# A change to a kernel

A Trainium2 kernel in raw Bass. Each change is traced through the code before it is run; then its result is given, and at the end why.

## The inputs

From the reference program:

~~~python
kernel_name = 'mk_prb_d2_jaxref_r4_11d51d'
~~~

The reference program's inputs, by name, type and shape:

~~~text
L0_attn_x: float32 [4, 1024, 256]
L0_attn_Wq: float32 [256, 256]
L0_attn_Wk: float32 [256, 256]
L0_attn_Wv: float32 [256, 256]
L0_attn_Wfc: float32 [256, 256]
L0_attn_bfc: float32 [256]
L0_attn_gamma: float32 [256]
L0_attn_beta: float32 [256]
L0_ffn_W1: float32 [256, 1024]
L0_ffn_b1: float32 [1024]
L0_ffn_W2: float32 [1024, 256]
L0_ffn_b2: float32 [256]
L1_attn_ln1_w: float32 [256]
L1_attn_ln1_b: float32 [256]
L1_attn_Wqk: float32 [64, 256]
L1_attn_bqk: float32 [64]
L1_attn_Wv: float32 [512, 256]
L1_attn_bv: float32 [512]
L1_attn_Wg: float32 [512, 256]
L1_attn_bg: float32 [512]
L1_attn_Wo: float32 [256, 512]
L1_attn_bo: float32 [256]
L1_attn_ln2_w: float32 [256]
L1_attn_ln2_b: float32 [256]
L1_attn_gamma: float32 [4, 64]
L1_attn_beta: float32 [4, 64]
L1_attn_pos_emb: float32 [65]
L1_ffn_Wg: float32 [8, 256]
L1_ffn_W1: float32 [8, 512, 256]
L1_ffn_b1: float32 [8, 512]
L1_ffn_A1: float32 [8, 16, 256]
L1_ffn_B1: float32 [8, 512, 16]
L1_ffn_W2: float32 [8, 256, 512]
L1_ffn_b2: float32 [8, 256]
L1_ffn_A2: float32 [8, 16, 512]
L1_ffn_B2: float32 [8, 256, 16]
L1_ffn_W3: float32 [8, 512, 256]
L1_ffn_b3: float32 [8, 512]
L1_ffn_A3: float32 [8, 16, 256]
L1_ffn_B3: float32 [8, 512, 16]
~~~

## The kernel

This version passes the check below. Parts that the changes do not touch are left out, as marked.

~~~python
import math
import numpy as np
import concourse.bass as bass
from concourse import mybir
from contextlib import ExitStack
F32 = mybir.dt.float32
I32 = mybir.dt.int32
F32R = mybir.dt.float32r
ALU = mybir.AluOpType
ACT = mybir.ActivationFunctionType
AX = mybir.AxisListType
P = 128
BATCH, SEQ, DIM = 4, 1024, 256
TOKENS = BATCH * SEQ
TPB = SEQ // P
TILES = TOKENS // P
DC = DIM // P
INTER = 1024
IC = INTER // P
E, HID, R, TOPK = 8, 512, 16, 2
HC = HID // P
EXPERT = 3 * DC * HID
BIASES = 2 * HID + DIM
PIECE = 32
STACK = 3 * PIECE
LORA = HID + DIM
QK, H1, GROUP, MAXREL = 64, 512, 64, 32
EC = H1 // P
SLOTS_T = TOKENS * TOPK // P + E - 1
SLOTS = SLOTS_T * P
CLEAR = -(-SLOTS_T // (3 * E))
EPS = 1e-5
MASKED = -3.0e38
NB = BATCH // 2
GATED = 4
RINGS = 3
# ... lines 37 to 43 stand in the diff
        LT:4 W1:8 EP:7 AV:5 TP:6 S:7 W1:9 W1:10 FC:4 LT:5 W1:11 W1:12 AV:6 TP:7 EP:8 W1:13 W1:14 W1:15 FC:5 LT:6
        XT:0+ EP:9 AV:7 EP:10 XT:1+ FC:6 W2:4 LT:7 EP:11 W2:5 VV:0+ PT:0+ W2:6 PT:2+ EP:0+ XT:2+ FC:7 W2:7 XT:3+
        RT:0 VV:1+ EP:1+ S:0+ RL:0 S:1+ RT:1 PT:1+ VV:2+ TP:0+ PT:3+ RL:1 W1:0+ S:2+ RT:2 AV:0+ TP:1+ W1:1+ S:3+
        LT:0+ W1:2+ EP:2+ RL:2 W1:3+ AV:1+ TP:2+ VV:3+ EP:3+ S:4+ RT:3 FC:0+ W1:4+ LT:1+ W1:5+ AV:2+ TP:3+
    """,
    "scalar": """
        W1:5 TP:3 EL:3 W1:6 LT:2 EX:5 W1:7 TP:4 EL:4 LT:3 EL:5 TP:5 LT:4 EX:6 W1:8 TP:6 EL:6 EL:7 W1:9 W1:10 LT:5
        EX:7 W1:11 W1:12 TP:7 W1:13 W1:14 EL:8 LT:6 W1:15 XT:0+ EL:9 XT:1+ LT:7 VV:0+ GX:0- EL:10 PT:0+ EL:11
        PT:2+ XT:2+ XT:3+ RT:0 VV:1+ EL:0+ EX:0+ RT:1 PT:1+ TP:0+ VV:2+ PT:3+ EX:1+ W1:0+ EL:1+ RT:2 TP:1+ W1:1+
        EX:2+ W1:2+ LT:0+ EX:3+ TP:2+ W1:3+ VV:3+ RT:3 EL:2+ LT:1+ W1:4+ EX:4+
    """,
    "vector": """
        AV:2 W1:4 RL:3- W1:5 TP:3 S:5 FC:1 LT:2 EP:4 SA:2 W1:6 W1:7 TP:4 ST:0+ AV:3 SA:3 ST:1+ FC:2 S:6 EP:5 LT:3
        AV:4 W2:0 ST:2+ W2:1 TP:5 FC:3 W2:2 EP:6 ST:3+ VA:0+ LT:4 EP:7 W2:3 SA:4 AV:5 X1:0 TP:6 W1:8 S:7 SA:5
        FC:4 W1:9 LT:5 W1:10 NM:0+ W1:11 AV:6 W1:12 EP:8 TP:7 SA:6 W1:13 W1:14 FC:5 LT:6 EP:9 W1:15 TK:0- XT:0+
        AV:7 EP:10 X1:1 SA:7 FC:6 W2:4 XT:1+ LT:7 EP:11 NM:1+ W2:5 N1:0 VV:0+ PT:0+ N1:1 W2:6 EP:0+ PT:2+ XT:2+
# ... lines 60 to 98 left out
    at, out = 0, {}
# ... lines 100 to 103 left out
OF = (2, 3, 0, 1)
class Room:
    def __init__(self, nc, at, size):
        self.nc, self.at, self.end = nc, at, at + size
    def take(self, name, shape, dt=F32):
        got = self.nc.alloc_sbuf_tensor_at(name, shape, dt, offset=self.at)
        self.at += -(-4 * math.prod(shape[1:]) // 32) * 32
        assert self.at <= self.end, (name, self.at, self.end)
        return got
def build(nc, io, out):
    ctx = ExitStack()
    def sb(name, shape, dt=F32):
        return ctx.enter_context(nc.sbuf_tensor(name, shape, dt))
    def sem(name):
        return ctx.enter_context(nc.semaphore(name))
    with ctx:
# ... lines 120 to 122 left out
        keep = {
            "held": {e: sem(f"{e}_held") for e in ("tensor", "vector", "gpsimd")},
            "ident": sb("ident", [P, P]),
            "r2": sb("r2", [P, TILES]), "gates": sb("gates", [P, TOPK, TILES]),
            "rout": sb("router", [P, DC, E]), "idx": sb("idx", [P, TOPK, TILES]),
# ... lines 128 to 130 left out
        scr = {
            "x1": nc.dram_tensor("x1_scratch", [TOKENS, DIM], F32).ap(),
            "xn1": nc.dram_tensor("xn1_scratch", [TOKENS, TOPK, ROW], F32).ap(),
            "x2": nc.dram_tensor("x2_scratch", [TOKENS // 2, DIM], F32).ap(),
            "xs": nc.dram_tensor("slot_rows_scratch", [SLOTS, ROW], F32).ap(),
            "ys": nc.dram_tensor("slot_results_scratch", [SLOTS, DIM], F32).ap(),
            "experts": nc.dram_tensor("experts_scratch", [E, P, 2, EXPERT], F32).ap(),
# ... lines 138 to 147 left out
        dense, old = layer0(nc, io, keep, scr, psum, ctx)
# ... lines 149 to 152 left out
        first = attention(nc, io, keep, scr, psum, 0, out, ctx, dense)
        experts = moe(nc, io, keep, scr, psum, ctx, first)
        second = attention(nc, io, keep, scr, psum, 1, out, ctx, experts)
        with nc.Block() as block:
            def program(engine, handle):
                unit = [stage[engine](handle) for stage in (dense, first, experts, second)]
# ... lines 159 to 165 left out
def tile_rooms(nc, keep, old):
    a = Room(nc, *old["weights"])
    keep["gT"] = a.take("gT", [P, GATED, 512])
    keep["v"] = a.take("v1", [P, TPB, H1])
    keep["lkT"], keep["lkv"] = a.take("lkT", [P, TPB, P]), a.take("lkv", [P, H1])
    keep["att"], keep["attw"] = a.take("att", [P, TPB, P]), a.take("attw", [P, 2, 4, P])
    keep["ln2_w"], keep["ln2_b"] = a.take("ln2_w", [P, DIM]), a.take("ln2_b", [P, DIM])
    keep["y"] = a.take("y1", [P, 4, DIM])
    a = Room(nc, *old["columns"])
    keep["bias"], keep["slot"] = a.take("distance_bias", [P, P]), a.take("slot", [P, TOPK, TILES], I32)
    keep["tile_rank"] = a.take("tile_rank", [P, SLOTS_T], I32)
    keep["rank_expert"], keep["rank_end"] = a.take("rank_expert", [P, E], I32), a.take("rank_end", [P, E], I32)
    keep["sty"], keep["mvy"] = a.take("sty", [P, 2, 6]), a.take("mvy", [P, 4, 2])
    keep["vey"], keep["rsy"], keep["half"] = a.take("vey", [P, 4]), a.take("rsy", [P, 4]), a.take("half1", [P, 2])
    a = Room(nc, *old["pT"])
    chain = (a.at, 11 * 1024)
    keep["raw"] = {n: a.take(f"{n}_raw", [P, DC, w]) for n, w in WEIGHTS1}
    keep["spread"] = a.take("spread", [P, DC, P])
    keep["before"], keep["ones"] = a.take("before", [P, P]), a.take("ones", [P, P])
    keep["iota8"], keep["iotaT"] = a.take("iota8", [P, E]), a.take("iotaT", [P, SLOTS_T])
    keep["bv"], keep["bo"], keep["cols1"] = a.take("bv", [P, H1]), a.take("bo", [P, DIM]), a.take("cols1", [P, 18])
    a = Room(nc, *chain)
    for n in ("chosen1", "chosen2", "chosen", "tot", "within"):
        keep[n] = a.take(n, [P, TILES, E])
    keep["cum"] = a.take("cum", [P, 2, TILES, E])
    keep["te"], keep["ti"] = a.take("te", [P, 6, E]), a.take("ti", [P, 2, E], I32)
    keep["per_tile"] = a.take("per_tile", [P, SLOTS_T * E])
    keep["rank"], keep["chosen_by"] = a.take("rank", [P, 3, E]), a.take("chosen_by", [P, E, E])
    keep["last_rank"], keep["slotf"] = a.take("last_rank", [P, 1]), a.take("slotf", [P, TOPK, TILES])
    keep["tilef"] = a.take("tilef", [P, SLOTS_T])
    a = Room(nc, *chain)
    keep["expert_bias"] = a.take("expert_bias", [P, 2, BIASES])
    a = Room(nc, *old["v"])
    keep.update({n: a.take(n, [P, 2, DC, w], F32R) for n, w in WEIGHTS1})
    keep["wo1"] = a.take("wo1", [P, EC, DIM])
    keep["turn"] = Room(nc, *old["xp"]).take("turn", [P, 2, SEQ])
    keep["uT"] = Room(nc, *old["xnT"]).take("uT", [P, 2, DC, SEQ], F32R)
    a = Room(nc, *old["hT"])
    keep["offset"], keep["x"] = a.take("offset", [P, 2, SEQ]), a.take("x1b", [P, TPB, DIM])
    keep["headA"], keep["headB"] = a.take("headA", [P, SEQ]), a.take("headB", [P, SEQ])
    heads = a.at
    keep["q"], keep["r"] = a.take("q", [P, 2, 512]), a.take("r", [P, 2, 512])
# ... lines 208 to 214 stand in the diff
    a = Room(nc, at + ring - 1024, ring + 1024)
    keep["zx"], keep["x_second"] = a.take("first_half", [P, NB, TPB, DIM]), a.take("x_second", [P, TPB, DIM])
    a = Room(nc, *old["weights"])
    keep["gsT"], keep["xsT"] = a.take("gsT", [P, 2, 2, HC, P], F32R), a.take("xsT", [P, 2, 2, DC, P], F32R)
    for n in ("h1", "h3", "g"):
        keep[f"slots_{n}"] = a.take(f"slots_{n}", [P, 2, HID])
    keep["ys"] = a.take("ys_ring", [P, SENT, DIM])
def layer0(nc, io, keep, scr, psum, ctx):
    old = {}
    def sb(name, shape, dt=F32):
        return ctx.enter_context(nc.sbuf_tensor(name, shape, dt))
    def sem(name):
        return ctx.enter_context(nc.semaphore(name))
    def place():
        return -(-nc.sbuf_base // 32) * 32
    T_AT = {u: n for (stage, u), n in T_NUMBERS.items() if stage == 0}
# ... lines 231 to 266 left out
    raw = sb("raw", [P, 2, 2 * HID])
# ... lines 268 to 270 left out
    folds = sb("folded_matrix", [P, 2, 2 * HID], F32R)
# ... lines 272 to 285 left out
    zeros = sb("zeros", [P, ROW])
# ... lines 287 to 291 left out
    xrT = sb("xn1T", [P, 2, DC, P])
    logit = sb("logit", [P, TPB, E])
    top = sb("top", [P, TPB, 8])
    topi = sb("topi", [P, TPB, 8], mybir.dt.uint32)
    prob = xp
    xn = xp[:].rearrange("p a (t d) -> p (a t) d", d=DIM)
    w10 = xb[:, 1, :, :].rearrange("p t d -> p (t d)").rearrange("p (c n) -> p c n", c=DC)
    wv0, wfc0 = (raw[:, 1, k * HID:(k + 1) * HID].rearrange("p (c n) -> p c n", c=DC) for k in range(2))
    wqT, wkT = (fold[:, k, :].rearrange("p (c n) -> p c n", c=DC) for k in range(2))
    average = hid[:, 0, DC * P:(DC + 1) * P]
    beta_rows = hid[:, 0, 0:DC * P].rearrange("p (c n) -> p c n", c=DC)
    rows = hid[:, 1, :].rearrange("p (c n) -> p c n", c=2)
    attn_w_in, ffn_w_in, const_in = sem("attn_weights_in"), sem("ffn_weights_in"), sem("consts_in")
    x_in, x1_stored = sem("x_in"), [sem(f"x1_stored{h}") for h in range(2)]
    xn1_stored = [[sem(f"xn1_stored{i}_{h}") for h in range(2)] for i in range(2)]
    weights_in, lora_in = [sem(f"expert_weights_in{i}") for i in range(2)], sem("expert_lora_in")
# ... lines 308 to 314 stand in the diff
    p_step, p_held, v_held = sem("gpsimd_step"), keep["held"]["gpsimd"], keep["held"]["vector"]
    pre_done, wqk_high, wqk_split = sem("pre_products_done"), sem("wqk_high"), sem("wqk_split")
    attn_split, ffn_high, ffn_split = sem("attn_weights_split"), sem("ffn_weights_high"), sem("ffn_weights_split")
    beta_spread, half_ready = sem("beta_spread"), sem("half_ready")
    zeros_ready, cleared = sem("zeros_ready"), sem("slots_cleared")
    t_done, t_taken = keep["attention_signals"]["t_done"], keep["attention_signals"]["t_taken"]
    g_done = sem("product_done")
    g_taken = [sem(f"product_taken{i}") for i in range(len(G))]
    high_ready, hid_low = sem("high_ready"), sem("hidden_low_ready")
    s_done, max_ready, probs_ready = sem("scores_done"), sem("max_ready"), sem("probs_ready")
    var_ready, rstd_ready, xn_ready, bias_added = (sem("var_ready"), sem("rstd_ready"), sem("xn_ready"),
                                                   sem("bias_added"))
    avar_ready, arstd_ready = sem("attn_var_ready"), sem("attn_rstd_ready")
    var1_ready, rstd1_ready, xn1_ready = sem("var1_ready"), sem("rstd1_ready"), sem("xn1_ready")
    v_step, rinv_ready, stats1_ready = sem("vector_step"), sem("sum_inverted"), sem("stats1_ready")
    x_b = io["L0_attn_x"].rearrange("b (t p) d -> b p t d", p=P)
    x1_b = scr["x1"].rearrange("(b t p) d -> b p t d", p=P, t=TPB)
    xn1_b = scr["xn1"].rearrange("(b t p) k d -> b p t k d", p=P, t=TPB)
# ... lines 333 to 346 left out
    def tiles_of(b):
        return slice(TPB * OF[b], TPB * (OF[b] + 1))
    def fold_part(n, part):
        return folds[:, part, (n % 2) * 512:(n % 2 + 1) * 512]
    def sync(sp):
        sp.dma_start(xb[:, 0, :, :], x_b[OF[0]]).then_inc(x_in, 16)
# ... lines 353 to 358 left out
        sp.dma_start(rows[:, 0, :], io["L0_attn_bfc"].to_broadcast([P, DIM])).then_inc(const_in, 16)
        sp.dma_start(rows[:, 1, :], io["L0_ffn_b2"].to_broadcast([P, DIM])).then_inc(const_in, 16)
# ... lines 361 to 364 left out
        def unit(u):
            b, kind, n = u
            m = 6 * b + n
            if kind == "LX" and b:
                if b == 1:
                    sp.wait_ge(ffn_split, 2)
                else:
                    for h in range(2):
                        sp.wait_ge(xn1_stored[b % 2][h], 16 * TOPK * (b // 2))
                    sp.wait_ge(t_done, T_AT[(b - 2, "RT", TPB // 2 - 1)] + 1)
                sp.dma_start(xb[:, b % 2, :, :], x_b[OF[b]]).then_inc(x_in, 16)
            elif kind == "LW":
                if m == 1:
                    sp.wait_ge(attn_split, 4)
                elif m >= 2:
                    q = 2 * (m - 2) + 1
                    sp.wait_ge(*taken_g((q // 12, "EP", q % 12)))
                sp.dma_start(raw[:, m % 2, :], io["expert_weights"][m]).then_inc(weights_in[m % 2], 16)
            elif kind == "LL":
                if m:
                    sp.wait_ge(factors_ready, m)
                sp.dma_start(lora[0:STACK, :], io["expert_lora"][m]).then_inc(lora_in, 16)
            elif kind == "SM":
                at = 2 * HID * (m % 3)
                sp.wait_ge(matrix_ready, 2 * m + 2)
                sp.dma_start(scr["experts"][m // 3, :, :, at:at + 2 * HID], folds[:].bitcast(F32)).then_inc(matrix_out, 16)
# ... lines 391 to 396 stand in the diff
            elif kind == "SX":
                rows_of = slice(4 * n, 4 * n + 4)
                if b == BATCH - 1 and n:
                    sp.wait_ge(*taken_g((b, "W2", 5)))
                    sp.dma_start(x1_b[OF[b]][:, 4:6, :], xb[:, b % 2, 4:6, :]).then_inc(x1_ahead, 16)
                    rows_of = slice(6, 8)
                sp.wait_ge(*taken_g((b, "W2", 4 * n + 3)))
                sp.dma_start(x1_b[OF[b]][:, rows_of, :], xb[:, b % 2, rows_of, :]).then_inc(x1_stored[n], 16)
            elif kind == "SN":
                rows_of = slice(4 * n, 4 * n + 4)
                sp.wait_ge(xn1_ready, TPB * b + 4 * n + 4)
                for k in range(TOPK):
                    sp.dma_start(xn1_b[OF[b]][:, rows_of, k, 0:DIM], xb[:, b % 2, rows_of, :]).then_inc(xn1_stored[b % 2][n], 16)
# ... lines 410 to 416 stand in the diff
        tt = nc.gpsimd.tensor_tensor
        steps = [0]
        def own(ins):
            steps[0] += 1
            ins.then_inc(p_step, 1)
            hold(pool, p_held, p_step, steps[0])
        def factors(m):
            i, w = m % 2, HID if m % 3 == 2 else DIM
            high, low = slice(PIECE, 2 * PIECE), slice(2 * PIECE, STACK)
            hold(pool, p_held, lora_in, 16 * (m + 1))
            if m >= 2:
                pool.wait_ge(g_done, G_AT[((m - 2) // 6, "EP", 2 * ((m - 2) % 6) + 1)] + 1)
            own(nc.gpsimd.tensor_copy(loras[0:STACK, i, :], lora[0:STACK, :]))
            own(tt(loras[high, i, 0:w], lora[high, 0:w], loras[high, i, 0:w], ALU.subtract))
            own(tt(loras[low, i, w:], lora[low, w:], loras[low, i, w:], ALU.subtract))
            pool.sem_inc(factors_ready, 1)
        nc.gpsimd.memset(half[:], -0.5).then_inc(half_ready, 1)
        nc.gpsimd.memset(zeros[:], 0.0).then_inc(zeros_ready, 1)
        pool.wait_ge(half_ready, 1)
        def unit(u):
# ... lines 437 to 464 left out
            elif kind == "F1":
                pool.wait_ge(varn_ready, b + 1)
                tt(keep["r2"][:, tiles_of(b)], varn[:], half[:], ALU.pow).then_inc(r2_ready, 1)
        return unit
    def tensor(pe):
# ... lines 470 to 503 left out
        def unit(u):
# ... lines 505 to 596 left out
            elif kind == "EP":
# ... lines 598 to 603 left out
                else:
                    for h in range(2):
                        last = mm(o[:, h * DIM:(h + 1) * DIM],
                                  loras[0:STACK, j % 2, (2 * c + h) * P:(2 * c + h + 1) * P],
                                  loras[0:STACK, j % 2, HID:], start=True, stop=True)
# ... lines 609 to 627 left out
    def scalar(act):
# ... lines 629 to 642 left out
        def unit(u):
# ... lines 644 to 659 left out
            elif kind == "EX":
                act.wait_ge(max_ready, TPB * b + n + 1)
                nc.scalar.activation(prob[:, n % 2, 0:(n + 1) * P], s_bank(n)[:, 0:(n + 1) * P], ACT.Exp,
                                     bias=nmx[:, n % 2:n % 2 + 1],
# ... lines 664 to 671 left out
            elif kind == "W1":
                o, bias, q = g_of(u), cols[:, 4 + n % IC:5 + n % IC], 2 * IC * b + n
# ... lines 674 to 677 left out
                nc.scalar.activation(hT[:, 0, n % IC, :], o, ACT.Relu, bias=bias)
                nc.scalar.activation(hid[:, n % 2, :], o, ACT.Relu, bias=bias).then_inc(taken_g(u)[0], 1)
# ... lines 680 to 694 left out
    def vector(dve):
        tt, ts, stt = nc.vector.tensor_tensor, nc.vector.tensor_scalar, nc.vector.scalar_tensor_tensor
# ... lines 697 to 701 left out
        def prepare_weights():
            dve.wait_ge(const_in, 80)
            dve.wait_ge(attn_w_in, 48)
            for c in range(DC):
                last = ts(beta_rows[:, c, :], ident[:], 0.0, cols[:, 2 + c:3 + c], ALU.mult, ALU.add)
# ... lines 707 to 710 left out
            stt(out=flat[1], in0=G[0], scalar=1.0 / 16.0, in1=flat[0], op0=ALU.mult, op1=ALU.subtract
# ... lines 712 to 715 left out
            for c in range(DC):
                last = ts(wfc0[:, c, :], wfc0[:, c, :], cols[:, c:c + 1], None, ALU.mult)
# ... lines 718 to 735 left out
        def unit(u):
# ... lines 737 to 750 left out
            elif kind == "NM":
# ... lines 752 to 754 left out
                for t in range(4 * n, 4 * n + 4):
                    ts(xn[:, t, :], x[:, t, :], mv[:, t, 0:1], rs[:, t:t + 1], ALU.subtract, ALU.mult).then_inc(xn_ready, 1)
# ... lines 757 to 778 left out
            elif kind == "AV":
                o = g_full(u)
                dve.wait_ge(rinv_ready, TPB * b + n + 1)
                stt(out=res[:], in0=o[:, 0:DIM], scalar=rinv[:, n % 4:n % 4 + 1], in1=v32[:, n, :],
                    op0=ALU.mult, op1=ALU.add).then_inc(taken_g(u)[0], 1)
# ... lines 784 to 793 left out
            elif kind == "FC":
# ... lines 795 to 797 left out
                stt(out=x[:, n, :], in0=o[:, 0:DIM], scalar=rsa[:, n:n + 1], in1=x[:, n, :],
                    op0=ALU.mult, op1=ALU.add).then_inc(taken_g(u)[0], 1)
# ... lines 800 to 812 left out
            elif kind == "N1":
                if b == BATCH - 1 and n == 2:
                    hold(dve, v_held, x1_ahead, 16)
# ... lines 816 to 818 left out
                for t in (2 * n, 2 * n + 1):
                    ts(x[:, t, :], x[:, t, :], mv1[:, t, 0:1], rs1[:, t:t + 1], ALU.subtract, ALU.mult).then_inc(xn1_ready, 1)
            elif kind == "F1":
                if b:
                    dve.wait_ge(r2_ready, b)
                own(tt(varn[:], mv1[:, :, 1], rs1[:], ALU.mult))
                own(tt(varn[:], varn[:], rs1[:], ALU.mult))
# ... lines 826 to 848 left out
            elif kind == "TK":
                tiles = tiles_of(b)
                tt(diff[:], top[:, :, 0], top[:, :, 1], ALU.subtract).then_inc(diff_ready, 1)
                for k in range(TOPK):
# ... lines 853 to 855 left out
            elif kind == "TG":
                g0, g1 = (keep["gates"][:, k, tiles_of(b)] for k in range(TOPK))
                dve.wait_ge(ed_ready, b + 1)
                ts(g1, ed[:], 1.0, None, ALU.add).then_inc(g_step, 1)
                hold(dve, v_held, g_step, 2 * b + 1)
                nc.vector.reciprocal(g0, g1).then_inc(g_step, 1)
                hold(dve, v_held, g_step, 2 * b + 2)
                tt(g1, g0, ed[:], ALU.mult).then_inc(gates_ready, 1)
        return unit
    def stored(engine, b):
        for h in range(2):
            engine.wait_ge(xn1_stored[b % 2][h], 16 * TOPK * (b // 2 + 1))
    def x1_rows(engine, b):
        for h in range(2):
            engine.wait_ge(x1_stored[h], 16 * (b + 1))
        if b == BATCH - 1:
            engine.wait_ge(x1_ahead, 16)
    def bank_last(i):
        return max((u for u in G_AT if g_uses(u) and G_AT[u] % len(G) == i), key=lambda u: G_AT[u])
# ... lines 875 to 880 stand in the diff
            "rows_weighed": taken_g((last, "AV", TPB - 1)), "hidden_read": taken_g((last, "W2", TPB - 1)),
            "r2_ready": lambda b: (r2_ready, b + 1), "routed": lambda b: (t_done, T_AT[(b, "RT", TPB // 2 - 1)] + 1),
            "bank_last": bank_last, "bank_taken": lambda i: taken_g(bank_last(i))}, old
ATTENTION_UNITS = (
{
    "tensor": """
        UT:0 BP:0 BP:1 UT:1 UT:2 BP:2 UT:3 QK:0 QR:0 VV:0 VV:1 VV:2 QR:1 VV:3 CN:0 GA:0 VV:4 QK:1 VV:5 KT:0 GA:1
        VV:6 VV:7 GA:2 AT:0 GA:3 AT:1 KT:1 GA:4 LK:0 GA:5 OO:0 OO:1 OO:2 OO:3 GA:6 GA:7 UT:4 YY:0 UT:5 OO:4 VV:8
        YY:1 UT:6 VV:9 YY:2 OO:5 QR:2 VV:10 UT:7 QK:2 VV:11 YY:3 GA:8 OO:6 VV:12 OO:7 QR:3 QK:3 VV:13 YY:4 GA:9
        KT:2 VV:14 YY:5 VV:15 YY:6 YY:7 KT:3 AT:2 AT:3 LK:1 GA:10 GA:11 OO:8 OO:9 OO:10 GA:12 OO:11 GA:13 OO:12
        YY:8 YY:9 YY:10 GA:14 GA:15 OO:13 OO:14 OO:15 YY:11 YY:12 YY:13 YY:14 YY:15
    """,
    "scalar": """
        UR:0 WH:0 UT:0 WH:1 UR:1 OF:0 UR:2 UT:1 UR:3 UT:2 WH:2 UT:3 OF:1 QK:0 QR:0 VV:0 VV:1 GA:0 QR:1 QK:1 VV:2 GA:1 VV:3
        VV:4 KT:0 VV:5 VV:6 GA:2 UR:4 VV:7 KT:1 GA:3 LK:0 GA:4 GA:5 UR:5 GA:6 UT:4 GA:7 UR:6 UT:5 UR:7 UT:6 QK:2
# ... lines 896 to 898 left out
    "vector": """
        SD:0 UT:0 WL:0 FB:0 UT:1 FB:1 WL:1 FB:2 UT:2 UT:3 CH:0 OF:0 QC:0 VV:0 WL:2 RS:0 VV:1 OF:1 HA:0 VV:2 CH:1
# ... lines 901 to 972 left out
def experts_order(engine):
    def turn(j, units):
        return [(kind, j + ahead) for kind, ahead in units if j + ahead < SLOTS_T]
    if engine == "sync":
        first = [("ML", j) for j in range(ROUND)]
        return first + [u for j in range(SLOTS_T) for u in ([("MU", 0)] if j == 2 * ROUND else []) + [("MT", j)]]
# ... lines 979 to 987 left out
TURN = {
# ... lines 989 to 991 left out
    "scalar": """
        UR:0 WH:0 GX:0@2 EL:10@3 UT:0 EL:11@3 WH:1 RT:0@3 UR:1 RT:1@3 OF:0 RT:2@3 UR:2 RT:3@3 UT:1 UR:3 UT:2 WH:2
        UT:3 OF:1 QK:0 QR:0 GX:0@3
    """,
    "vector": """
        SD:0 UT:0 FC:7@3 W2:7@3 X1:3@3 N1:2@3 WL:0 N1:3@3 FB:0 RL:0@3 RL:1@3 UT:1 FB:1 RL:2@3 WL:1 FB:2 RL:3@3 UT:2
        UT:3 TK:0@3 CH:0 F1:0@3 OF:0 TG:0@2 QC:0 VV:0 WL:2 RS:0 VV:1 OF:1 TG:0@3
# ... lines 999 to 1004 left out
def turn_of_stage(engine, dense, units):
# ... lines 1006 to 1010 left out
    first = [u for u in dense if u not in order]
    rest = [u for u in units if u not in order]
    banks = [[u for u in p if u[0] == 0 and g_uses(u[1])] for p in (dense, first + order)]
# ... lines 1014 to 1038 left out
def load_rows(sp, keep, scr, what, half, b, to=None):
    at = BATCH // 2 * half + b
    if what == "u":
        rows, to = scr["xn1"].rearrange("(b t p) k d -> b p t k d", p=P, t=TPB)[at][:, :, 0, 0:DIM], keep["u"][:, b, :, :]
    else:
        rows = scr["x1"].rearrange("(b t p) d -> b p t d", p=P, t=TPB)[at]
    sp.dma_start(keep[what][:] if to is None else to, rows).then_inc(keep[f"{what}_in"], 16)
def attention(nc, io, keep, scr, psum, half, out, ctx, before):
    tag = f"_{half}"
    def sem(name):
        return ctx.enter_context(nc.semaphore(name + tag))
    dense = before
# ... lines 1051 to 1063 left out
    sty, mvy, vey, rsy, ring, zx = (keep[n] for n in ("sty", "mvy", "vey", "rsy", "ring", "zx"))
# ... lines 1065 to 1089 left out
    x2_b = scr["x2"].rearrange("(b t p) d -> b p t d", p=P, t=TPB)
    out_b = out.rearrange("b (t p) d -> b p t d", p=P)
    x1_b = scr["x1"].rearrange("(b t p) d -> b p t d", p=P, t=TPB)
# ... lines 1093 to 1112 left out
    def all_added(name, t):
        return added[name][t % 4], 16 * TOPK * (t // 4 + 1)
# ... lines 1115 to 1118 left out
    def sync(sp):
        def unit(un):
            kind, n = un
            if kind == "LC" and n == 0:
                sp.wait_ge(*dense["scores_done"])
# ... lines 1124 to 1126 left out
                sp.dma_start(bv[:], io["L1_attn_bv"].to_broadcast([P, H1])).then_inc(row_in, 16)
                sp.dma_start(keep["bo"][:], io["L1_attn_bo"].to_broadcast([P, DIM])).then_inc(row_in, 16)
                for name in ("before", "ones", "iota8", "iotaT"):
                    sp.dma_start(keep[name][:], io[name]).then_inc(keep["chain_in"], 16)
            elif kind == "LC" and n == 1:
                for read in dense["probs_turned"]:
                    sp.wait_ge(*read)
                sp.dma_start(turn[:], io["turn"]).then_inc(row_in, 16)
            elif kind == "LC" and n == 3:
                sp.wait_ge(*dense["rows_weighed"])
                sp.dma_start(wo1[:], io["L1_attn_Wo"].rearrange("(c p) n -> p c n", p=P)).then_inc(keep["late_in"], 16)
            elif kind == "LC" and n == 2:
                sp.wait_ge(*dense["columns_read"])
                sp.wait_ge(*dense["crow_read"])
                sp.dma_start(keep["bias"][:], io["distance_bias"]).then_inc(keep["late_in"], 16)
                sp.wait_ge(*dense["hidden_read"])
                sp.dma_start(keep["ln2_w"][:], io["L1_attn_ln2_w"].to_broadcast([P, DIM])).then_inc(keep["late_in"], 16)
                sp.dma_start(keep["ln2_b"][:], io["L1_attn_ln2_b"].to_broadcast([P, DIM])).then_inc(keep["late_in"], 16)
            elif kind == "LX" and (n or half == 0):
                if half == 0 and n == 0:
                    sp.wait_ge(*dense["hidden_read"])
                    dense["x1_rows"](sp, BATCH - 1)
# ... lines 1149 to 1151 left out
                        sp.wait_ge(stored[h], 16)
                        sp.dma_start(x[1][:, rows_of, :], x1_b[1][:, rows_of, :]).then_inc(x_in, 16)
                else:
                    load_rows(sp, keep, scr, "x", half, n, x[n][:])
            elif kind == "SX":
                b, rows_of = n // 2, slice(n % 2 * 4, n % 2 * 4 + 4)
                to = out_b[b + NB] if half else x2_b[b]
                if half and n == 2 * NB - 1:
                    for t in range(*rows_of.indices(TPB)):
                        sp.wait_ge(x_ready, T0 + TPB * b + t + 1)
                        sp.dma_start(to[:, t, :], x[b][:, t, :]).then_inc(stored[n], 16)
                else:
                    sp.wait_ge(x_ready, T0 + 4 * n + 4)
                    sp.dma_start(to[:, rows_of, :], x[b][:, rows_of, :]).then_inc(stored[n], 16)
            elif kind == "RG":
                if n == 0:
# ... lines 1168 to 1173 stand in the diff
                elif n == RINGS - 1:
                    sp.wait_ge(t_done, T_AT[("UT", TPB // 2 - 1)] + 1)
                sp.dma_start(ring[i][:], scr["xn1"][pair].rearrange("(t p) k d -> p t (k d)", p=P)
                             ).then_inc(ring_in[i], 16)
            elif kind == "LZ":
                if n == 0:
                    sp.wait_ge(*before["rows_out"])
                    before["experts_in"](sp)
                sp.dma_start(zx[:, n, :, :], x2_b[n]).then_inc(z_in[n], 16)
            elif kind == "EN":
                for q4 in range(2 * NB - 1):
                    sp.wait_ge(stored[q4], 16 * (half + 1))
                sp.wait_ge(stored[2 * NB - 1], 16 * (1 + TPB // 2))
                sp.wait_ge(z_stored, 16 * 2 * NB)
            elif kind == "SZ":
                b, rows_of = n // 2, slice(n % 2 * 4, n % 2 * 4 + 4)
# ... lines 1190 to 1193 left out
    def gpsimd(pool):
        def index(k, t):
            return bass.IndirectOffsetOnAxis(ap=keep["slot"][:, k, t:t + 1], axis=0)
        def add_rows(target, t, k, tile_at, name):
            if k or t >= 4:
                pool.wait_ge(added[name][t % 4], 16 * (TOPK * (t // 4) + k))
            nc.gpsimd.indirect_dma_start(out=target, out_offset=None, in_=scr["ys"], in_offset=index(k, tile_at),
                                         bounds_check=SLOTS - 1, compute_op=ALU.add).then_inc(added[name][t % 4], 16)
        chosen_first = []
        def unit(un):
# ... lines 1204 to 1208 left out
            elif kind == "SC":
                if n == 0:
                    pool.wait_ge(slots_ready, 1)
                    pool.wait_ge(*dense["cleared"])
                i = n // 2 % RINGS
                pool.wait_ge(ring_in[i], 16 * (n // 2 // RINGS + 1))
                for k in range(TOPK):
                    nc.gpsimd.indirect_dma_start(out=scr["xs"], out_offset=index(k, n),
                                                 in_=ring[i][:, n % 2, k * ROW:(k + 1) * ROW],
                                                 in_offset=None, bounds_check=SLOTS - 1).then_inc(moved[i], 16)
            elif kind == "LE":
                if n == 0:
                    pool.wait_ge(ranks_ready, 2)
                    pool.wait_ge(*dense["matrix_out"])
                    chosen_first.append(expert_of_rank(pool, keep, 0))
                load_expert_part(pool, io, keep, scr, 0, n, chosen_first[0])
# ... lines 1225 to 1237 left out
    def tensor(pe):
# ... lines 1239 to 1245 left out
        def g_bank(un):
# ... lines 1247 to 1255 left out
            else:
                pe.wait_ge(*dense["bank_taken"](i % 4))
# ... lines 1258 to 1270 left out
        def unit(un):
# ... lines 1272 to 1352 left out
            elif kind == "BP":
                S = psum["S"][0]
                if n == 0:
                    pe.wait_ge(w_in, 16 * len(WEIGHTS1))
                    pe.wait_ge(c_in, 16)
                    pe.wait_ge(*dense["scores_taken"])
# ... lines 1359 to 1373 left out
            elif kind == "CN":
# ... lines 1375 to 1378 left out
                mm(o[:, 0:TILES * E], keep["before"][:], bo, start=True, stop=True)
                mm(o[:, TILES * E:2 * TILES * E], keep["ones"][:], bo, start=True, stop=True).then_inc(done, 1)
        return unit
    def scalar(act):
        def copy(o, i, scale=1.0):
            return nc.scalar.activation(o, i, ACT.Copy, scale=scale)
        def unit(un):
            kind, n = un
            if kind == "UR":
                b = n // 4
                if n % 4 == 0 and half == 0:
                    act.wait_ge(*dense["r2_ready"](2 + b))
                    act.wait_ge(*dense["routed"](2 + b))
                    dense["stored"](act, 2 + b)
# ... lines 1393 to 1397 left out
            elif kind == "WH":
                name = WEIGHTS1[n][0]
                if n == 0:
                    act.wait_ge(c_in, 16)
                    act.wait_ge(w_in, 16 * len(WEIGHTS1))
                    act.wait_ge(*dense["rows_weighed"])
# ... lines 1404 to 1406 left out
            elif kind == "OF":
                act.wait_ge(*dense["hidden_read"])
# ... lines 1409 to 1421 left out
            elif kind in ("QK", "QR"):
                to, bias = (q, cols[:, 8:9]) if kind == "QK" else (r, cols[:, 9:10])
                if n >= 2:
                    act.wait_ge(headB_ready, H0 + n - 1)
                nc.scalar.activation(to[:, n % 2, :], g_full(act, un), ACT.Silu, bias=bias).then_inc(g_free(un)[0], 1)
# ... lines 1427 to 1433 left out
            elif kind == "GA":
                if n >= GATED:
                    act.wait_ge(*g_free(("OO", n - GATED)))
                nc.scalar.activation(gT[:, n % GATED, :], g_full(act, un), ACT.Silu,
                                     bias=cols[:, 4 + n % EC:5 + n % EC]).then_inc(g_free(un)[0], 1)
        return unit
    def vector(dve):
        steps = keep["attention_steps"]
        tt, ts, stt = nc.vector.tensor_tensor, nc.vector.tensor_scalar, nc.vector.scalar_tensor_tensor
# ... lines 1443 to 1449 left out
        def unit(un):
            kind, n = un
            if kind == "SD":
                dve.wait_ge(c_in, 16)
                for c in range(DC):
                    last = ts(spread[:, c, :], ident[:], 0.0, cols[:, 2 + c:3 + c], ALU.mult, ALU.add)
                last.then_inc(spread_ready, 1)
            elif kind == "WL":
                name = WEIGHTS1[n][0]
                dve.wait_ge(w_high, n + 1)
                for c in range(DC):
                    last = stt(out=keep[name][:, 1, c, :], in0=raw[name][:, c, :], scalar=cols[:, c:c + 1],
                               in1=keep[name][:, 0, c, :], op0=ALU.mult, op1=ALU.subtract)
# ... lines 1463 to 1473 left out
            elif kind == "OF":
# ... lines 1475 to 1479 left out
                stt(out=keep["offset"][:, n, :], in0=turn[:, 1, :], scalar=cols[:, 16 + n:17 + n],
                    in1=keep["offset"][:, n, :], op0=ALU.mult, op1=ALU.add).then_inc(offset_step, 1)
# ... lines 1482 to 1487 left out
            elif kind in ("QC", "RS"):
                to = q if kind == "QC" else r
                dve.wait_ge(*g_free(("QK" if kind == "QC" else "QR", n)))
                tt(to[:, n % 2, :], to[:, n % 2, :], turn[:, int(kind == "RS"), n % 2 * 512:(n % 2 + 1) * 512], ALU.mult
                   ).then_inc(turned, 1)
            elif kind in ("HA", "HB"):
# ... lines 1494 to 1503 left out
                own(stt(out=head[:, at], in0=q[:, n % 2, :], scalar=cols[:, 10 + p:11 + p], in1=keep["offset"][:, p, at],
                        op0=ALU.mult, op1=ALU.add))
                stt(out=head[:, at], in0=r[:, n % 2, :], scalar=cols[:, 12 + p:13 + p], in1=head[:, at],
                    op0=ALU.mult, op1=ALU.add).then_inc(ready, 1)
# ... lines 1508 to 1512 left out
            elif kind == "XB":
# ... lines 1514 to 1516 left out
                tt(x[n][:], x[n][:], row("ln2_b").unsqueeze(1).to_broadcast([P, TPB, DIM]), ALU.add).then_inc(x_biased, 1)
            elif kind == "AT":
# ... lines 1519 to 1523 left out
                stt(out=attw[:, i], in0=g_full(dve, un).rearrange("p (t i) -> p t i", i=P), scalar=1.0 / GROUP,
                    in1=keep["bias"][:].unsqueeze(1).to_broadcast([P, 4, P]), op0=ALU.mult, op1=ALU.add
                    ).then_inc(g_free(un)[0], 1)
                hold(dve, v_held, *g_free(un))
                stt(out=att[:, 4 * i:4 * i + 4, :], in0=attw[:, i], scalar=0.0, in1=attw[:, i], op0=ALU.max, op1=ALU.mult
                    ).then_inc(att_ready, 1)
            elif kind == "OO":
# ... lines 1531 to 1534 left out
                tt(oT[:, h % 2, e, :], g_full(dve, un), gT[:, n % GATED, :], ALU.mult).then_inc(g_free(un)[0], 1)
# ... lines 1536 to 1549 left out
            elif kind == "YF":
                dve.wait_ge(rstd_ready, (T0 + n + 1) // 2)
                for i in (n % 4 - 1, n % 4):
                    own(stt(out=y[:, i, :], in0=y[:, i, :], scalar=mvy[:, i, 0:1], in1=row("ln2_w"), op0=ALU.subtract,
                            op1=ALU.mult), wait=False)
                hold(dve, v_held, x_biased, B0 + n // TPB + 1)
                for t, step in ((n - 1, steps[0] - 1), (n, steps[0])):
# ... lines 1557 to 1560 left out
                    stt(out=rows, in0=y[:, i, :], scalar=rsy[:, i:i + 1], in1=rows, op0=ALU.mult, op1=ALU.add
                        ).then_inc(x_ready, 1)
            elif kind == "CH":
                if n == 0:
                    every = keep["iota8"][:].unsqueeze(1).to_broadcast([P, TILES, E])
                    dve.wait_ge(keep["chain_in"], 64)
                    for k, m in enumerate((first, second)):
                        last = tt(m[:], keep["idx"][:, k, :].unsqueeze(2).to_broadcast([P, TILES, E]), every, ALU.is_equal)
                    own(last)
                    tt(both[:], first[:], second[:], ALU.add).then_inc(chosen, 1)
                elif n == 1:
                    o = g_full(dve, ("CN", 0))
                    nc.vector.tensor_copy(within[:].rearrange("p t e -> p (t e)"), o[:, 0:TILES * E])
                    tc = o[:, TILES * E:2 * TILES * E].rearrange("p (t e) -> p t e", e=E)
# ... lines 1575 to 1577 left out
                elif n in (2, 3, 4):
                    for j in {2: (0, 1), 3: (2, 3), 4: (4,)}[n]:
                        k, step = j % 2, 1 << j
                        nc.vector.tensor_copy(cum[:, 1 - k, 0:step, :], cum[:, k, 0:step, :])
                        own(tt(cum[:, 1 - k, step:, :], cum[:, k, step:, :], cum[:, k, 0:TILES - step, :], ALU.add))
                    if n == 4:
                        own(ts(ti[:, 0, :], cum[:, 1, TILES - 1, :], 127.0, None, ALU.add))
# ... lines 1585 to 1592 left out
                elif n == 6:
                    own(tt(te[:, 2, :], te[:, 1, :], te[:, 5, :], ALU.subtract))
                    own(ts(te[:, 3, :], te[:, 2, :], float(P), None, ALU.mult))
                    own(tt(pos[:], cum[:, 1, :, :], tot[:], ALU.subtract))
                    own(tt(pos[:], pos[:], within[:], ALU.add))
                    own(tt(pos[:], pos[:], te[:, 3, :].unsqueeze(1).to_broadcast([P, TILES, E]), ALU.add))
                elif n == 7:
                    for m in (first, second):
                        last = tt(m[:], m[:], pos[:], ALU.mult)
# ... lines 1602 to 1613 left out
                elif n == 9:
                    counts = rank[:, 1, :]
                    own(tt(chosen_by[:], keep["iota8"][:].unsqueeze(2).to_broadcast([P, E, E]),
                           counts.unsqueeze(1).to_broadcast([P, E, E]), ALU.is_ge))
# ... lines 1618 to 1620 left out
                elif n == 10:
                    own(tt(ge, keep["iotaT"][:].unsqueeze(2).to_broadcast([P, SLOTS_T, E]),
                           te[:, 1, :].unsqueeze(1).to_broadcast([P, SLOTS_T, E]), ALU.is_ge))
                    own(tt(ge, ge, te[:, 4, :].unsqueeze(1).to_broadcast([P, SLOTS_T, E]), ALU.mult))
# ... lines 1625 to 1627 left out
                elif n == 11:
                    own(tt(upto_rank, keep["iota8"][:].unsqueeze(2).to_broadcast([P, E, SLOTS_T]),
                           tilef[:].unsqueeze(1).to_broadcast([P, E, SLOTS_T]), ALU.is_ge))
# ... lines 1631 to 1640 left out
def moved_in_all(i):
    return 2 * 16 * TOPK * len(range(i, TILES // 2, RINGS))
def expert_of_rank(pool, keep, j):
    return pool.value_load(keep["rank_expert"][0:1, j:j + 1], min_val=0, max_val=E - 1)
def load_expert_part(pool, io, keep, scr, j, m, e):
    arrived, slot = keep["expert_in"][j % 2][m], j % 2
    at = slice(2 * HID * m, 2 * HID * (m + 1))
    pool.dma_start(keep["experts"][:, 1 - slot, :, at].bitcast(F32),
                   scr["experts"][bass.ds(e, 1), :, :, at].rearrange("e p h n -> (e p) h n")).then_inc(arrived, 16)
    if m != 1:
        at = slice(0, 2 * HID) if m == 0 else slice(2 * HID, BIASES)
        pool.dma_start(keep["expert_bias"][:, slot, at],
                       io["expert_bias"][bass.ds(e, 1), at].to_broadcast([P, at.stop - at.start])).then_inc(arrived, 16)
PARTS_IN = (32, 16, 32)
def moe(nc, io, keep, scr, psum, ctx, before):
    def sem(name):
        return ctx.enter_context(nc.semaphore(name))
# ... lines 1658 to 1660 left out
    YB = [b[:, 0:DIM] for b in banks[4:6]]
    ident, experts, table = keep["ident"], keep["experts"], keep["tile_rank"]
    brow = keep["expert_bias"]
    RING = SENT
    xs, xT, gT, y = (keep[n] for n in ("xs_ring", "xsT", "gsT", "ys"))
    h1, h3, g = (keep[f"slots_{n}"] for n in ("h1", "h3", "g"))
    expert_ready, loader_held = keep["expert_ready"], keep["held"]["gpsimd"]
    x_high, g_high = sem("slots_high_ready"), sem("gated_high_ready")
    x_in = [sem(f"slots_in{i}") for i in range(ROUND)]
    y_out = [sem(f"slots_out{i}") for i in range(RING)]
# ... lines 1671 to 1675 left out
    xs_d = scr["xs"].rearrange("(s p) d -> s p d", p=P)
    ys_d = scr["ys"].rearrange("(s p) d -> s p d", p=P)
    def expert(eng, s):
        return eng.value_load(table[0:1, s:s + 1], min_val=0, max_val=E - 1)
    def sync(sp):
        def unit(un):
            kind, j = un
            if kind == "ML":
# ... lines 1684 to 1687 left out
                sp.dma_start(xs[:, j % ROUND, :], xs_d[j]).then_inc(x_in[j % ROUND], 16)
            elif kind == "MT":
                sp.wait_ge(y_taken, j + 1)
                if j + ROUND < SLOTS_T:
                    sp.dma_start(xs[:, j % ROUND, :], xs_d[j + ROUND]).then_inc(x_in[j % ROUND], 16)
                sp.dma_start(ys_d[j], y[:, j % RING, :]).then_inc(y_out[j % RING], 16)
            elif kind == "MU":
                for b in range(NB):
                    load_rows(sp, keep, scr, "u", 1, b)
                for q in range(2 * NB):
                    sp.wait_ge(keep["attention_signals"]["stored"][q], 16)
                load_rows(sp, keep, scr, "x", 1, 0)
        return unit
    def gpsimd(pool):
# ... lines 1702 to 1704 left out
        def loaded(e, parts, left=None):
# ... lines 1706 to 1709 left out
            for m in parts:
                load_expert_part(pool, io, keep, scr, e, m, of)
# ... lines 1712 to 1727 left out
    def tensor(pe):
        mm, tr = nc.tensor.matmul, nc.tensor.transpose
        def rows(j):
            pe.wait_ge(x_in[j % ROUND], 16 * (j // ROUND + 1))
# ... lines 1732 to 1736 left out
            for c in range(DC):
                last = tr(T[0][:, c * P:(c + 1) * P], xs[:, j % ROUND, c * P:(c + 1) * P], ident[:])
# ... lines 1739 to 1744 left out
        def hidden(j, e, m):
# ... lines 1746 to 1752 left out
            for c in range(DC):
                last = times(H[j % 2][m], [xT[:, j % 2, i, c, :] for i in range(2)], e, (DC * m + c) * HID, HID,
# ... lines 1755 to 1765 left out
        def out_rows(j, e):
# ... lines 1767 to 1772 left out
            for c in range(HC):
                ins = times(YB[j % 2], [gT[:, j % 2, i, c, :] for i in range(2)], e, 2 * DC * HID + c * DIM, DIM,
# ... lines 1775 to 1789 left out
    def scalar(act):
# ... lines 1791 to 1798 left out
        def silu(j):
            act.wait_ge(h1_ready, j + 1)
            nc.scalar.activation(h1[:, j % 2, :], h1[:, j % 2, :], ACT.Silu).then_inc(s_ready, 1)
# ... lines 1802 to 1805 left out
    def vector(dve):
        tt, stt = nc.vector.tensor_tensor, nc.vector.scalar_tensor_tensor
        def bias(e, at, n):
            return brow[:, bass.ds(e % 2, 1), at:at + n].rearrange("p o n -> p (o n)")
        def low(parts, bank, high, taken, s):
            dve.wait_ge(high, s + 1)
            flat = [parts[i].rearrange("p c q -> p (c q)") for i in range(2)]
            tt(flat[1], bank, flat[0], ALU.subtract).then_inc(taken, 1)
        def rows(j):
            low([xT[:, j % 2, i, :, :] for i in range(2)], T[0][:, 0:DIM], x_high, xt_taken, j)
        def gated(j):
            low([gT[:, j % 2, i, :, :] for i in range(2)], T[1][:], g_high, gt_taken, j)
        def h1_bias(j, e):
            s = j
            dve.wait_ge(expert_ready[0], e + 1)
            dve.wait_ge(h_done, 2 * s + 1)
            tt(h1[:, j % 2, :], H[j % 2][0], bias(e, 0, HID), ALU.add).then_inc(h1_ready, 1)
        def gate(j, e):
            s, i = j, j % 2
            dve.wait_ge(h_done, 2 * s + 2)
# ... lines 1826 to 1839 stand in the diff
            kind, j = un
            if kind == "MR":
                rows(j)
                of[j] = expert(dve, j)
            elif kind == "MA":
                h1_bias(j, of[j])
            elif kind == "MC":
                gate(j, of[j])
            elif kind == "MG":
                gated(j)
            elif kind == "MO":
                out_rows(j, of[j])
        return unit
    def results_stored(engine):
        for k in range(RING):
            engine.wait_ge(y_out[k], 16 * len(range(k, SLOTS_T, RING)))
# ... lines 1856 to 1897 left out
def expert_layouts(data):
    weights = np.zeros((E, 3, P, 2 * HID), np.float32)
    lora = np.zeros((E, 3, STACK, LORA), np.float32)
    for m, name in enumerate(("1", "3", "2")):
        w, a, b = (data["L1_ffn_" + k + name] for k in "WAB")
        k, wide = (DC, DIM) if m < 2 else (HC, HID)
        weights[:, m] = w.transpose(0, 2, 1).reshape(E, k, P, -1).transpose(0, 2, 1, 3).reshape(E, P, 2 * HID)
# ... lines 1905 to 1908 left out
    return weights.reshape(3 * E, P, 2 * HID), lora.reshape(3 * E, STACK, LORA)
# ... lines 1910 to 1918 left out
def kernel(**inputs):
# ... lines 1920 to 1941 left out
    for n, a in {**data, **laid, **constants()}.items():
        a = np.ascontiguousarray(a)
        arrays[f"in_{n}"] = a
        io[n] = nc.dram_tensor(f"in_{n}", a.shape, mybir.dt.from_np(a.dtype), kind="ExternalInput").ap()
# ... lines 1946 to 1949 left out
~~~

## The check

Each version is built for the chip and then run in the instruction-level simulator with its race detector on. The run must end, and the outputs must be finite and agree with the reference within bounds. A version can fail by a data race, a semaphore race, a deadlock, NaN or inf, wrong values, a read of memory that it has not written, or a refusal by the build. The simulator fills memory that was never written with NaN and refuses most reads of bytes that still belong to an earlier tile. The race detector takes semaphore waits and drains, with what follows from them, as order. Queue order serves between TensorE's matmuls and transposes, except in the row-tile case below; on another engine it does not order a compute instruction's write after an earlier compute instruction's read, whatever the distance. It also counts as data races, when nothing orders them, two engines on one PSUM bank and 32-partition quadrant, reads included; two matmuls from different row tiles of one tiling mode into one bank and quadrant; and two Pool instructions in which different Q7 cores both read or both write the same 16 partitions, the cores being counted from each operand's start partition. A wait on an engine's compute instruction covers its earlier compute instructions. Most reads of SBUF or PSUM bytes last written under another tensor's name are refused, padding included.

## Change 1, to the kernel above

~~~diff
--- before.py
+++ after.py
@@ -37,7 +37,7 @@
 ROUND = 6
 SENT = 4
 WEIGHTS1 = (("wqk1", 4 * QK), ("wv1", H1), ("wg1", H1))
-ROW = DIM + 1
+ROW = DIM + 16
 LAYER0_UNITS = {
     "tensor": """
         RL:3- W1:6 S:5 FC:1 LT:2 EP:4 W1:7 AV:3 TP:4 FC:2 S:6 EP:5 W2:0 LT:3 AV:4 W2:1 TP:5 FC:3 W2:2 EP:6 W2:3
@@ -208,7 +208,7 @@
     keep["xs_ring"] = Room(nc, heads, 8 * 1024).take("xs_ring", [P, ROUND, ROW])
     at, ring = old["rest"][0], 4 * 2 * EXPERT
     keep["oT"] = Room(nc, at, 16 * 1024).take("oT", [P, 2, EC, 512])
-    keep["ring"] = [Room(nc, at + 16 * 1024 + 4128 * i, 4128).take(f"ring{i}", [P, 2, TOPK * ROW]) for i in range(2)]
+    keep["ring"] = [Room(nc, at + 16 * 1024 + 4352 * i, 4352).take(f"ring{i}", [P, 2, TOPK * ROW]) for i in range(2)]
     keep["ring"].append(Room(nc, *old["rows"]).take("ring2", [P, 2, TOPK * ROW]))
     at = (nc.sbuf_usable_end - 2 * ring) // 32 * 32
     keep["experts"] = nc.alloc_sbuf_tensor_at("expert_ring", [P, 2, 2, EXPERT], F32R, offset=at)
@@ -308,7 +308,7 @@
     late_in, scaled_fc = sem("late_consts_in"), sem("fc_scaled")
     gates_ready, gates_stored, diff_ready, ed_ready = (sem("gates_ready"), sem("gates_stored"), sem("diff_ready"),
                                                        sem("gate_exponents_ready"))
-    x1_ahead = sem("last_x1_ahead")
+    x1_ahead, pads_cleared = sem("last_x1_ahead"), sem("row_pads_cleared")
     varn_ready, r2_ready, g_step = sem("xn1_var_ready"), sem("r2_ready"), sem("gate_step")
     matrix_out, matrix_ready = sem("matrix_out"), sem("matrix_parts_ready")
     factors_ready = sem("factors_ready")
@@ -391,6 +391,10 @@
             elif kind == "CL":
                 if m == 0:
                     sp.wait_ge(zeros_ready, 1)
+                    for k in range(TOPK):
+                        sp.dma_start(scr["xn1"].rearrange("(t p) k d -> p t k d", p=P)[:, :, k, DIM + 1:ROW],
+                                     zeros[:, DIM + 1:ROW].unsqueeze(1).to_broadcast([P, TILES, ROW - DIM - 1]),
+                                     allow_slow_non_contiguous=True).then_inc(pads_cleared, 16)
                 end = min((m + 1) * CLEAR, SLOTS_T)
                 sp.dma_start(scr["xs"].rearrange("(p s) d -> p s d", p=P)[:, m * CLEAR:end, :],
                              zeros[:].unsqueeze(1).to_broadcast([P, end - m * CLEAR, ROW])).then_inc(cleared, 16)
@@ -410,7 +414,7 @@
             elif kind == "SG":
                 sp.wait_ge(gates_ready, b + 1)
                 for k in range(TOPK):
-                    sp.dma_start(xn1_b[OF[b]][:, :, k, DIM:ROW], keep["gates"][:, k, tiles_of(b)].unsqueeze(2),
+                    sp.dma_start(xn1_b[OF[b]][:, :, k, DIM:DIM + 1], keep["gates"][:, k, tiles_of(b)].unsqueeze(2),
                                  allow_slow_non_contiguous=True).then_inc(gates_stored, 16)
         return unit
     def gpsimd(pool):
@@ -875,6 +879,7 @@
     last = BATCH - 1
     return {"sync": sync, "gpsimd": gpsimd, "tensor": tensor, "scalar": scalar, "vector": vector, "stored": stored,
             "x1_rows": x1_rows, "gates_stored": (gates_stored, 16 * TOPK * BATCH), "cleared": (cleared, 16 * 3 * E),
+            "pads_cleared": (pads_cleared, 16 * TOPK),
             "matrix_out": (matrix_out, 16 * 3 * E), "scores_taken": (probs_ready, TPB * BATCH),
             "scores_done": (s_done, TPB * BATCH), "columns_read": taken_g((last, "W1", 2 * IC - 1)),
             "crow_read": (bias_added, TPB * BATCH), "probs_turned": [taken_t((last, "TP", TPB - 1), k) for k in range(2)],
@@ -1168,6 +1173,7 @@
                     for b in range(2, BATCH):
                         dense["stored"](sp, b)
                     sp.wait_ge(*dense["gates_stored"])
+                    sp.wait_ge(*dense["pads_cleared"])
                 i, pair = n % RINGS, slice(2 * n * P, (2 * n + 2) * P)
                 if n >= RINGS:
                     sp.wait_ge(moved[i], 2 * 16 * TOPK * (n // RINGS))
@@ -1826,14 +1832,14 @@
             tt(h3[:, i, :], H[i][1], bias(e, HID, HID), ALU.add).then_inc(h_taken, 1)
             dve.wait_ge(h_taken, s + 1)
             dve.wait_ge(s_ready, s + 1)
-            stt(out=g[:, i, :], in0=h1[:, i, :], scalar=xs[:, j % ROUND, DIM:ROW], in1=h3[:, i, :], op0=ALU.mult, op1=ALU.mult
+            stt(out=g[:, i, :], in0=h1[:, i, :], scalar=xs[:, j % ROUND, DIM:DIM + 1], in1=h3[:, i, :], op0=ALU.mult, op1=ALU.mult
                 ).then_inc(g_ready, 1)
         def out_rows(j, e):
             s = j
             dve.wait_ge(y_done, s + 1)
             if j >= RING:
                 dve.wait_ge(y_out[j % RING], 16 * (j // RING))
-            stt(out=y[:, j % RING, :], in0=bias(e, 2 * HID, DIM), scalar=xs[:, j % ROUND, DIM:ROW], in1=YB[j % 2],
+            stt(out=y[:, j % RING, :], in0=bias(e, 2 * HID, DIM), scalar=xs[:, j % ROUND, DIM:DIM + 1], in1=YB[j % 2],
                 op0=ALU.mult, op1=ALU.add).then_inc(y_taken, 1)
         of = {}
         def unit(un):
~~~

### Trace

1. The diff, in order.
- `ROW` goes from 257 to 272. It sets the widths of `xn1_scratch`, `slot_rows_scratch`, `zeros`, `xs_ring`, the three token rings, the `SC` scatter rows and the `CL` rows.
- The pitch and room of rings 0 and 1 go from 4128 to 4352 bytes.
- New semaphore `pads_cleared`.
- `CL` with m == 0 gains two DMAs from `zeros` into columns 257..271 of `xn1_scratch`.
- `SG` writes `DIM:DIM + 1` instead of `DIM:ROW`.
- The layer 0 result dictionary gains `"pads_cleared": (pads_cleared, 16 * TOPK)`.
- `RG` n = 0 gains a wait on it.
- `gate` and `out_rows` take their scalar from `DIM:DIM + 1`.

2. Ring sizes. `take(f"ring{i}", [P, 2, TOPK * ROW])` needs 2 * 2 * 272 * 4 = 4352 bytes, which is 136 * 32. The room is 4352, so the assert holds with equality. `oT` is 2 * 4 * 512 * 4 = 16384 bytes. Ring 0 lies at rest + 16384..20736 and ring 1 at 20736..25088, without overlap. The old pair ended at 16384 + 8256 = 24640, so the new end is 448 bytes further.

3. Does that 448-byte tail meet a live tensor? `old["rest"]` is used only for its start, and its definition is left out. The expert ring starts at `nc.sbuf_usable_end - 2 * ring`, with ring = 4 * 2 * 3072 = 24576. Expert 0 goes to `keep["experts"][:, 1 - slot, ...]` with slot 0, thus the upper half, 24576 bytes beyond that start. Expert 1 takes the lower half. The waits before expert 1's load are left out, though a helper `moved_in_all(i)` that counts all scatters of a ring stands beside it. What layer 0 held under the tail is also unseen. The printed lines show no conflict, so this remains a placement risk without a demonstrated fault.

4. Ring 2 lies in `old["rows"]` and now needs 4352 bytes instead of 4112. The room's size is left out. Its first load, at n = 2, waits for `T_AT[("UT", TPB // 2 - 1)] + 1`, the fourth transpose unit. That fits a room made from row storage that the transposes read, but the exact size cannot be formed. A room of exactly 4128 bytes would trip the assert, and no printed line shows such a size.

5. `xs_ring` is 6 * 272 * 4 = 6528 bytes in `Room(nc, heads, 8 * 1024)`. It fits in 8192, and `q` plus `r` on those bytes are 4096 + 4096, so the slot ring does not reach beyond them. `zeros` grows from 1028 to 1088 bytes, at most 64 bytes of shift for later layer 0 tensors. That is small, and the total cannot be formed.

6. Who writes the source of the pad DMA? `nc.gpsimd.memset(zeros[:], 0.0).then_inc(zeros_ready, 1)` covers all 272 columns. `sp.wait_ge(zeros_ready, 1)` stands immediately before the new loop. Columns 257..271 of `zeros` are therefore written before the DMA reads them. Closed.

7. Shapes of the pad DMA. The destination `"(t p) k d -> p t k d"` with `[:, :, k, 257:272]` is [128, 32, 15]. The source is [128, 15], then [128, 1, 15], broadcast to [128, 32, 15], since `ROW - DIM - 1` = 15 and `TILES` = 32. The repeated access is on the source only; each destination element is named once. The partition is dim 0 on the SBUF side and the stride-0 step is within a partition. Runs are 60 bytes: 128 * 32 / 16 = 256 per engine plus the completion descriptor, far under 65,535. The Trainium skill's DMA page says that runs under 512 B are slow read-modify-writes. Could that lose a neighbour's store, since `SN` writes 0..255 and `SG` column 256 of the same row without waiting on the pads? That page's warning about lost updates concerns accumulating DMAs; these are plain copies to disjoint elements. `SG` itself is already a 4-byte-run store beside `SN` rows. The new access adds no shared element, so no data race follows from disjoint bytes.

8. Are all pads written? Tokens t * 128 + p for t = 0..31 cover 4096 rows, and k = 0 and 1 cover both copies. With `SN` on 0..255, `SG` on 256 and the pads on 257..271, each row has all 272 elements. `SG`'s destination is [128, 8, 1] against a source [128, 8, 1]; leaving `DIM:ROW` there would have made it 16 wide. Two DMAs per batch still give `16 * TOPK * BATCH` = 128 for `gates_stored`.

9. Semaphore arithmetic. `pads_cleared` gets 16 for each k, 32 in total, and the wait asks for 16 * 2 = 32. Two DMAs share it, and partial counts would be ambiguous, but only the full sum is waited for. Nothing else increments it. The `CL` 0 unit stands earlier on SP than the `RG` units of the next stage, and the pad DMAs wait for nothing beyond `zeros_ready`, which pool raises near its start. No cycle is formed. One more hardware semaphore is taken; the total cannot be checked from the printed declarations.

10. Readers of the pads. `ring[i]` loads `scr["xn1"][pair]` as [128, 2, 544], matching the ring tile. `RG` 0 waits for the pads on SP, and later `RG` units are on the same sequencer, so all sixteen loads are issued after completion: n = 0 into ring 0, n = 7 into ring 1, n = 15 into ring 0. `load_rows` for `"u"` reads only `0:DIM`. No other printed reader touches a pad.

11. The scatter. `SC` n = 0 uses ring 0 with columns 0..271 for k = 0 and 272..543 for k = 1; n = 31 uses pair 15, ring 0, row 1. Its source width is 272 and the destination row of `xs` is 272, so index * row length lands on row starts. It waits for `ring_in` and for `cleared`. Ring reuse at n = 3 waits for `moved[0]` at 2 * 16 * 2 = 64, unchanged by the width.

12. Clearing of `xs`. SLOTS_T = 64 + 7 = 71 and CLEAR = ceil(71 / 24) = 3. m = 0 clears 0..2, m = 11 clears 33..35 and m = 23 clears 69..70. Width 272 matches `zeros`. The 24 increments of 16 match `16 * 3 * E` = 384. Empty slots therefore hold zero pads and gates when `ML` and `MT` load them.

13. Scalars of the experts. `xs[:, j % ROUND, DIM:DIM + 1]` is [128, 1] fp32 in SBUF, a legal per-partition scalar for both `stt` calls. It names column 256, where `SG` put the gate. For j = 0, 35 and 70 the ring slots are 0, 5 and 4. `MT` reloads a slot after `y_taken`, after the last scalar read. The transposes take columns 0..255 only. Values do not change.

14. Weighing. The riskiest new access is the read of the pads through `RG`. It closes with `sp.wait_ge(*dense["pads_cleared"])` at 32. What remains open is placement: the unseen sizes of `old["rows"]` and of what lies behind rest + 24640. A refused room would come first, a race under ring 1's tail second; neither is shown. The forecast is that the version passes.

Verdict before the run: it passes the check (chance of passing: 77 in 100).

### Result

The version passed the check.

## Why change 1 passed

A near version produced NaN or inf:

~~~text
NonfiniteError: xn1_scratch has 7680 nan elements, 5.514705882352941%
~~~

From that version to this one:

~~~diff
--- before.py
+++ after.py
@@ -309,5 +309,5 @@
     gates_ready, gates_stored, diff_ready, ed_ready = (sem("gates_ready"), sem("gates_stored"), sem("diff_ready"),
                                                        sem("gate_exponents_ready"))
-    x1_ahead = sem("last_x1_ahead")
+    x1_ahead, pads_cleared = sem("last_x1_ahead"), sem("row_pads_cleared")
     varn_ready, r2_ready, g_step = sem("xn1_var_ready"), sem("r2_ready"), sem("gate_step")
     matrix_out, matrix_ready = sem("matrix_out"), sem("matrix_parts_ready")
@@ -392,4 +392,8 @@
                 if m == 0:
                     sp.wait_ge(zeros_ready, 1)
+                    for k in range(TOPK):
+                        sp.dma_start(scr["xn1"].rearrange("(t p) k d -> p t k d", p=P)[:, :, k, DIM + 1:ROW],
+                                     zeros[:, DIM + 1:ROW].unsqueeze(1).to_broadcast([P, TILES, ROW - DIM - 1]),
+                                     allow_slow_non_contiguous=True).then_inc(pads_cleared, 16)
                 end = min((m + 1) * CLEAR, SLOTS_T)
                 sp.dma_start(scr["xs"].rearrange("(p s) d -> p s d", p=P)[:, m * CLEAR:end, :],
@@ -876,4 +880,5 @@
     return {"sync": sync, "gpsimd": gpsimd, "tensor": tensor, "scalar": scalar, "vector": vector, "stored": stored,
             "x1_rows": x1_rows, "gates_stored": (gates_stored, 16 * TOPK * BATCH), "cleared": (cleared, 16 * 3 * E),
+            "pads_cleared": (pads_cleared, 16 * TOPK),
             "matrix_out": (matrix_out, 16 * 3 * E), "scores_taken": (probs_ready, TPB * BATCH),
             "scores_done": (s_done, TPB * BATCH), "columns_read": taken_g((last, "W1", 2 * IC - 1)),
@@ -1169,4 +1174,5 @@
                         dense["stored"](sp, b)
                     sp.wait_ge(*dense["gates_stored"])
+                    sp.wait_ge(*dense["pads_cleared"])
                 i, pair = n % RINGS, slice(2 * n * P, (2 * n + 2) * P)
                 if n >= RINGS:
~~~

The place most easily broken is columns 257 to 271 of `xn1_scratch`. `ROW` is now 272, `SN` writes `0:DIM` and `SG` only `DIM:DIM + 1`, yet `RG` loads whole rows as `(k d)`.

The new loop in `CL` 0 fills both copies of all 4096 tokens from `zeros`, itself covered by `memset(zeros[:], 0.0)` and `sp.wait_ge(zeros_ready, 1)`. Its two DMAs bring `pads_cleared` to 32, the value for which `RG` 0 waits through `sp.wait_ge(*dense["pads_cleared"])`.

The near version lacks the loop and the wait. Its message counts 7680 NaN elements, 5.5147 % of the read. One pair is 256 tokens times 2 copies times 15 pads = 7680, out of 256 * 544 = 139264. That is exactly the source of one `RG` load.

The deciding rule is the check's: memory never written holds NaN, and a DMA that reads it is caught, although no arithmetic uses the pads. Removing only the wait is not run.

Before the change, `SG` wrote `DIM:ROW` with `ROW` = 257, so the row had no pads. The pass settles nothing about the chip, including the 60-byte writes beside `SN` and `SG` data, which the DMA page calls read-modify-write below 512 B.

The trace in hindsight. The forecast was right. Steps 7, 8 and 10 decided it: the shape [128, 32, 15], full rows of 256 + 1 + 15 elements, and the whole-row reader behind the wait for 32. Step 14 named that read as the riskiest, and the near version failed there.

Step 9 rested on the order of `CL` 0 before `RG` on SP, whose unit lists are left out. Steps 3 and 4 left open the 448-byte tail and the size of `old["rows"]`; the clean build settles the size, and the passed run as a whole (race detector, refusal of reads of another tensor's bytes, output comparison) settles the tail for this version. The semaphore total in step 9 is settled by the build as well.

To carry over. When a DRAM row is padded and a DMA still moves whole rows, check that someone writes the pad columns of every row and copy, and that the first whole-row read waits for it, even if no computation uses them.
